# A change to a kernel

A Trainium2 kernel in raw Bass. Each change is traced through the code before it is run; then its result is given, and at the end why.

## The inputs

From the reference program:

~~~python
kernel_name = 'mk_rec_standalone_d1_rec_r8_88d6e7'
~~~

The reference program's inputs, by name, type and shape:

~~~text
r_visual: float32 [2048, 256]
r_user_id: int32 [2048]
r_hour: int32 [2048]
r_scale: float32 [2048, 1]
r_gender: int32 [2048]
r_age: int32 [2048]
r_attribute: int32 [2048]
L0_rec_user_emb: float32 [125000, 64]
L0_rec_hour_emb: float32 [24, 64]
L0_rec_gender_emb: float32 [2, 64]
L0_rec_age_emb: float32 [8, 64]
L0_rec_attr_emb: float32 [40, 64]
L0_rec_visu_w: float32 [64, 256]
L0_rec_visu_b: float32 [64]
L0_rec_fm_w: float32 [2, 125074]
L0_rec_fm_b: float32 [2]
L0_rec_w1: float32 [512, 384]
L0_rec_b1: float32 [512]
L0_rec_w2: float32 [512, 512]
L0_rec_b2: float32 [512]
L0_rec_w3: float32 [2, 512]
L0_rec_b3: float32 [2]
~~~

## The kernel

This version passes the check below. Parts that the changes do not touch are left out, as marked.

~~~python
import concourse.bass as bass
from concourse import mybir
from contextlib import ExitStack
P = 128
ROWS = 2048
GROUP = 256
TILES_PER_GROUP = GROUP // P
GROUPS = ROWS // GROUP
TILES = ROWS // P
EMB = 64
VIS = 256
HIDDEN = 512
HALF = HIDDEN // 2
KT = HIDDEN // P
FIELD_SIZES = (24, 2, 8, 40)
LOOKUP = sum(FIELD_SIZES)
BIAS_ROWS = 2
ROWS_A = LOOKUP + BIAS_ROWS
ROWS_B = LOOKUP - FIELD_SIZES[0]
USERS = 125000
VOCAB = USERS + LOOKUP
TAB_COLS = 2 * EMB + 4
SMALL = 4
REST_COLS = EMB + SMALL
FM_COLS = TAB_COLS + REST_COLS
ALONE = TILES - 2
FOLD_COLS = 2 * P
EARLY_COLS = FOLD_COLS + 3
VISW_COLS = 2 * EMB + 1
ADDED_TILES = 2
def rec_program(nc, visual, user_ids, lookup_inputs, scale_cols, user_emb, fm_user, hidden1_w, fold_w,
# ... lines 32 to 36 left out
    ALU = mybir.AluOpType
    ACT = mybir.ActivationFunctionType
    ctx = ExitStack()
    with ctx:
        def sb(name, shape, dt=fp32):
            return ctx.enter_context(nc.sbuf_tensor(name, shape, dt))
        def pb(name, shape, dt=fp32):
            return ctx.enter_context(nc.psum_tensor(name, shape, dt))
        def sem(name):
            return ctx.enter_context(nc.semaphore(name))
        def r(ap):
            return ap.bitcast(fp32r)
# ... lines 49 to 59 left out
        visb = visw_in[:, 2 * EMB:VISW_COLS]
        ident = sb("ident", [P, P])
# ... lines 62 to 85 left out
        user_rows = sb("user_rows", [P, TILES, EMB])
# ... lines 87 to 94 left out
        xa_hi = sb("xa_hi", [P, 2, GROUP])
        xa_lo = sb("xa_lo", [P, 2, GROUP])
# ... lines 97 to 127 left out
        ps_xa = pb("ps_xa", [P, 512])
        ps_h = [pb(f"ps_h{j}", [P, 2, GROUP]) for j in range(2)]
        ps_fm = pb("ps_fm", [P, 512])
        ps_l2 = [pb(f"ps_l2_{j}", [P, HIDDEN]) for j in range(4)]
        ids_in = sem("ids_in")
        early_in = sem("early_in")
        fold_in = sem("fold_in")
        bias_in = sem("bias_in")
        visw_in_done = sem("visw_in_done")
        ident_in = sem("ident_in")
        tab_in = sem("tab_in")
        lookups_in = [sem(f"lookups_in{g}") for g in range(GROUPS)]
        visual_in = [sem(f"visual_in{g}") for g in range(GROUPS)]
        w1_in = sem("w1_in")
        w2_in = [sem(f"w2_in{k}") for k in range(KT)]
        out_rows_in = sem("out_rows_in")
        scale_c_in = sem("scale_c_in")
        user_in = [sem(f"user_in{g}") for g in range(GROUPS)]
        fm_rows_in = sem("fm_rows_in")
        out_done = sem("out_done")
        dve_step = sem("dve_step")
        act_step = sem("act_step")
        emb_idx_ready = sem("emb_idx_ready")
        fm_idx_ready = sem("fm_idx_ready")
        tables_tanh = sem("tables_tanh")
        fold_done = sem("fold_done")
        fold_hi_done = sem("fold_hi_done")
        fold_lo_done = sem("fold_lo_done")
        w1_hi_done = sem("w1_hi_done")
        w1_lo_done = sem("w1_lo_done")
        w2_hi_done = [sem(f"w2_hi_done{k}") for k in range(KT)]
        w2_lo_done = [sem(f"w2_lo_done{k}") for k in range(KT)]
        tab_signed = sem("tab_signed")
        tab_done = sem("tab_done")
# ... lines 162 to 173 left out
        vis_lo_done = sem("vis_lo_done")
        vis_ready = sem("vis_ready")
        vis_rest_done = sem("vis_rest_done")
        vis_summed = sem("vis_summed")
        xa_ready = sem("xa_ready")
        xa_hi_done = sem("xa_hi_done")
        xa_lo_done = sem("xa_lo_done")
        h_ready = sem("h_ready")
        first_ready = sem("first_ready")
# ... lines 183 to 206 left out
        def tiles(g):
            return slice(g * TILES_PER_GROUP, (g + 1) * TILES_PER_GROUP)
        def codes(g):
            return lookup_in[:, g, 0, :]
        def scales(g):
            return lookup_in[:, g, 1, :].bitcast(fp32)
        def fold_bank(half):
            return (ps_fm, ps_l2[2])[half][:, 0:HALF]
        def xa_bank(g):
            return ps_fm if g == 1 else ps_xa
        def inputs_of(g):
            return xa_bank(g)[:, GROUP:2 * GROUP]
        def first_bank(m):
            return ps_h[m][:, 0, :] if m < 2 else ps_l2[3][:, (m - 2) * GROUP:(m - 1) * GROUP]
        def first_part(n):
            return (ps_h[n][:, 0, :], slice(n, n + 1)) if n < 2 else (ps_l2[3][:], slice(2, 4))
        def last_half(half):
            return ps_l2[(3, 0)[half]][:, half * HALF:(half + 1) * HALF]
        block = ctx.enter_context(nc.Block())
        @block.sync
        def _(sp):
            def group_in(g):
                sp.dma_start(vis_in[:, g], visual[:, g]).then_inc(visual_in[g], 16)
                sp.dma_start(lookup_in[:, g], lookup_inputs[:, g]).then_inc(lookups_in[g], 16)
            def w2_chunk(k):
                sp.dma_start(w2_raw[:, k, :], w2[:, k, :]).then_inc(w2_in[k], 16)
            sp.dma_start(ids[:], user_ids).then_inc(ids_in, 16)
            sp.dma_start(early[:], early_in_dram).then_inc(early_in, 16)
            sp.dma_start(fold_w_sb[:], fold_w).then_inc(fold_in, 16)
            sp.dma_start(visw_in[:], visu_w).then_inc(visw_in_done, 16)
            group_in(0)
            sp.dma_start(w1_raw[:], hidden1_w).then_inc(w1_in, 16)
            sp.dma_start(ident[:], identity).then_inc(ident_in, 16)
            sp.dma_start(vis_in[:, 1], visual[:, 1]).then_inc(visual_in[1], 16)
            w2_chunk(0)
            w2_chunk(1)
            w2_chunk(2)
            w2_chunk(3)
            sp.dma_start(lookup_in[:, 1], lookup_inputs[:, 1]).then_inc(lookups_in[1], 16)
            sp.dma_start(tab[:], lookup_tables).then_inc(tab_in, 16)
            sp.dma_start(scale_c[:], scale_cols).then_inc(scale_c_in, 16)
            sp.dma_start(out_b[:], out_rows.rearrange("(a j) n -> a j n", a=1)
                         .to_broadcast([P, 3, HIDDEN])).then_inc(out_rows_in, 16)
            for g in range(2, GROUPS):
                group_in(g)
            sp.wait_ge(probs_done, 3)
            sp.dma_start(out, probs[:]).then_inc(out_done, 16)
            sp.wait_ge(out_done, 16)
        @block.gpsimd
        def _(pool):
            def gather_users(lo, hi):
                for t in range(lo, hi):
                    nc.gpsimd.indirect_dma_start(
                        out=user_rows[:, t, :], out_offset=None, in_=user_emb,
                        in_offset=bass.IndirectOffsetOnAxis(ap=emb_idx[:, t:t + 1], axis=0),
                    ).then_inc(user_in[t // TILES_PER_GROUP], 16)
            nc.gpsimd.memset(fold_bias[:], 0.0).then_inc(bias_zeroed, 1)
            pool.wait_ge(emb_idx_ready, 1)
            gather_users(0, 4)
            pool.wait_ge(w2_in[KT - 1], 16)
            gather_users(4, TILES)
            pool.wait_ge(fm_idx_ready, 1)
            for t in range(TILES):
                nc.gpsimd.indirect_dma_start(
                    out=fm_rows[:, t, :], out_offset=None, in_=fm_user,
                    in_offset=bass.IndirectOffsetOnAxis(ap=fm_idx[:, t:t + 1], axis=0),
                ).then_inc(fm_rows_in, 16)
            for g in range(GROUPS):
                pool.wait_ge(user_in[g], 16 * TILES_PER_GROUP)
                pool.wait_ge(fm_face_done, g + 1)
                nc.gpsimd.tensor_tensor(out=fm_rest[:, tiles(g), :], in0=fm_small[:, tiles(g), SMALL:SMALL + EMB],
                                        in1=user_rows[:, tiles(g), :], op=ALU.add).then_inc(users_added, 1)
                pool.wait_ge(users_added, g + 1)
                pool.wait_ge(fm_taken, g + 1)
                nc.gpsimd.tensor_tensor(out=fm_total[:, tiles(g), :], in0=fm_sum[:, tiles(g), :],
                                        in1=fm_rest[:, tiles(g), :], op=ALU.add).then_inc(totals_ready, 1)
            both = lambda x: x.rearrange("p (t a) -> p t a", a=1).to_broadcast([P, ALONE, 2])
            pool.wait_ge(dots_done, ALONE)
            pool.wait_ge(base_done, 1)
            nc.gpsimd.tensor_tensor(out=logits[:], in0=mlp[:, 0:ALONE, :], in1=base[:, 0:ALONE, :],
                                    op=ALU.add).then_inc(early_logits, 1)
            pool.wait_ge(early_top, 1)
            nc.gpsimd.tensor_tensor(out=shifted[:], in0=logits[:], in1=both(top[:]),
                                    op=ALU.subtract).then_inc(logits_shifted, 1)
            pool.wait_ge(exp_done, 1)
            nc.gpsimd.tensor_tensor(out=denom[:, 0:ALONE], in0=expd[:, 0:ALONE, 0], in1=expd[:, 0:ALONE, 1],
                                    op=ALU.add).then_inc(early_sums, 1)
            pool.wait_ge(early_inv, 1)
            nc.gpsimd.tensor_tensor(out=probs[:, 0:ALONE, :], in0=expd[:, 0:ALONE, :], in1=both(inv[:, 0:ALONE]),
                                    op=ALU.mult).then_inc(probs_done, 1)
        @block.scalar
        def _(act):
            def round_scale(g, parity):
                act.wait_ge(lookups_in[g], 16)
                if g >= 2:
                    act.wait_ge(scale_merged, g - 1)
                nc.scalar.activation(scale_signed[:, parity, :].bitcast(fp32r), scales(g), ACT.Copy,
                                     scale=sign_of).then_inc(scale_rounded, 1)
            def visual_hi(g, parity):
                act.wait_ge(visual_in[g], 16)
                nc.scalar.activation(r(vis_hi[:, parity, :, :]), vis_in[:, g], ACT.Copy).then_inc(vis_hi_done, 1)
            def projection_rest(g):
                act.wait_ge(vis_ready, g + 1)
                if g >= 1:
                    act.wait_ge(vis_summed, g)
                nc.scalar.activation(vis_rest[EMB:P, :], xa_bank(g)[0:EMB, 0:GROUP],
                                     ACT.Copy).then_inc(vis_rest_done, 1)
            def inputs_hi(g, parity):
                act.wait_ge(xa_ready, g + 1)
                act.wait_ge(vis_summed, g + 1)
                nc.scalar.activation(r(xa_hi[:, parity, :]), inputs_of(g), ACT.Identity,
                                     bias=visb).then_inc(xa_hi_done, 1)
            def fm_scale(g, parity):
                act.wait_ge(fm_ready, g + 1)
                ps = ps_fm[:, 0:TILES_PER_GROUP * FM_COLS].rearrange("p (t c) -> p t c", c=FM_COLS)
                nc.scalar.activation(fm_small[:, tiles(g), :], ps[:, :, 2 * EMB:FM_COLS], ACT.Copy)
                for t in range(TILES_PER_GROUP):
                    tile = g * TILES_PER_GROUP + t
                    last = nc.scalar.activation(face_scaled[:, parity, t, :], ps[:, t, 0:EMB], ACT.Copy,
                                                scale=scale_c[:, tile:tile + 1])
                last.then_inc(fm_face_done, 1)
            def user_norms(g):
                act.wait_ge(user_in[g], 16 * TILES_PER_GROUP)
                for t in range(g * TILES_PER_GROUP, (g + 1) * TILES_PER_GROUP):
                    last = nc.scalar.activation(norm_out[:, t, :], user_rows[:, t, :], ACT.Square,
                                                accum_out=user_norm[:, t:t + 1])
                last.then_inc(user_norm_done, 1)
            def total_norms(g):
                act.wait_ge(totals_ready, g + 1)
                for t in range(g * TILES_PER_GROUP, (g + 1) * TILES_PER_GROUP):
                    last = nc.scalar.activation(total_out[:, t, :], fm_total[:, t, :], ACT.Square,
                                                accum_out=sum_sq[:, t:t + 1])
                last.then_inc(sum_sq_done, 1)
            def hidden_hi(g, parity, j):
                act.wait_ge(h_ready, (g - 1) * 2 + j + 1)
                nc.scalar.activation(r(h_hi[:, parity, 2 * j:2 * j + 2, :]), ps_h[j][:],
                                     ACT.Relu).then_inc(h_hi_done, 1)
            def first_hi(n):
                bank, ks = first_part(n)
                act.wait_ge(first_ready, n + 1)
                nc.scalar.activation(r(h_hi[:, 0, ks, :]).rearrange("p k r -> p (k r)"), bank,
                                     ACT.Relu).then_inc(first_hi_done, 1)
            def seed(tile):
                if tile >= 4:
                    act.wait_ge(dots_done, tile - 3)
                elif tile == 2:
                    act.wait_ge(fold_lo_done, 2)
                else:
                    act.wait_ge(first_lo_done, 3)
                nc.scalar.activation(ps_l2[tile % 4][:], b2_b, ACT.Copy).then_inc(l2_seeded, 1)
            def fold_half_hi(half):
                act.wait_ge(fold_done, half + 1)
                hc = slice(half * HALF, (half + 1) * HALF)
                nc.scalar.activation(r(fold_hi[:, hc]), fold_bank(half), ACT.Copy).then_inc(fold_hi_done, 1)
            def w2_split(k):
                act.wait_ge(w2_in[k], 16)
                nc.scalar.activation(r(w2_hi[:, k, :]), w2_raw[:, k, :], ACT.Copy).then_inc(w2_hi_done[k], 1)
            act.wait_ge(bias_zeroed, 1)
            nc.scalar.dma_start(fold_bias[LOOKUP:LOOKUP + 1, :], bias1).then_inc(bias_in, 16)
            act.wait_ge(early_in, 16)
            nc.scalar.activation(fold_t[EMB:P, 0, :], fold_t[EMB:P, 0, :], ACT.Tanh)
            nc.scalar.activation(fold_t[:, 1, :], fold_t[:, 1, :], ACT.Tanh).then_inc(tables_tanh, 1)
            act.wait_ge(visw_in_done, 16)
            nc.scalar.activation(r(visw_hi), visw, ACT.Copy).then_inc(visw_hi_done, 1)
            fold_half_hi(0)
            visual_hi(0, 0)
            round_scale(0, 0)
            fold_half_hi(1)
            projection_rest(0)
            act.wait_ge(w1_in, 16)
            nc.scalar.activation(r(w1_hi[:]), w1_raw[:], ACT.Copy).then_inc(w1_hi_done, 1)
            visual_hi(1, 1)
            inputs_hi(0, 0)
            w2_split(0)
            first_hi(0)
            first_hi(1)
            w2_split(1)
            first_hi(2)
            w2_split(2)
            w2_split(3)
            projection_rest(1)
            round_scale(1, 1)
            inputs_hi(1, 1)
            act.wait_ge(tab_in, 16)
            nc.scalar.activation(tab[:, 0:EMB], tab[:, 0:EMB], ACT.Tanh).then_inc(act_step, 1)
            act.wait_ge(act_step, 1)
            nc.scalar.activation(norm_sink[:, 0, :], tab[0:ROWS_A, EMB:2 * EMB], ACT.Square,
                                 accum_out=tab[0:ROWS_A, 2 * EMB + 2:2 * EMB + 3])
            nc.scalar.activation(norm_sink[:, 1, :], tab[0:ROWS_A, 0:EMB], ACT.Square,
                                 accum_out=tab[0:ROWS_A, 2 * EMB + 3:2 * EMB + 4]).then_inc(act_step, 1)
            act.wait_ge(act_step, 2)
            nc.scalar.activation(r(tab_all[:, 0:TAB_COLS]), tab[:], ACT.Copy, scale=sign_of).then_inc(tab_signed, 1)
            visual_hi(2, 0)
            act.wait_ge(out_rows_in, 16)
            seed(2)
            hidden_hi(1, 1, 0)
# ... lines 403 to 407 left out
            for g in range(1, GROUPS - 2):
                parity = g % 2
                inputs_hi(g + 1, 1 - parity)
                visual_hi(g + 2, parity)
                round_scale(g + 2, parity)
                if g == 1:
                    act.wait_ge(scale_c_in, 16)
                    fm_scale(0, 0)
                else:
                    if g == 2:
                        seed(6)
# ... lines 419 to 443 left out
            total_norms(GROUPS - 1)
            act.wait_ge(logits_shifted, 1)
            nc.scalar.activation(expd[:, 0:ALONE, :], shifted[:], ACT.Exp).then_inc(exp_done, 1)
            for n in range(2):
                act.wait_ge(alone_low, n + 1)
                nc.scalar.activation(expd[:, ALONE + n, :], negated[:, n, :], ACT.Exp, bias=lowest[:, n:n + 1],
                                     scale=-1.0, accum_out=denom[:, ALONE + n:ALONE + n + 1]).then_inc(alone_exp, 1)
        @block.vector
        def _(dve):
            linked = [0]
            def link(ins):
                linked[0] += 1
                ins.then_inc(dve_step, 1)
                dve.wait_ge(dve_step, linked[0])
            def merge_scale(g, parity):
                dve.wait_ge(scale_rounded, g + 1)
                nc.vector.scalar_tensor_tensor(out=scale_part[:, parity, :], in0=scales(g), scalar=rest_of,
                                               in1=scale_signed[:, parity, :], op0=ALU.mult,
                                               op1=ALU.add).then_inc(scale_merged, 1)
            def plain_hot(g, parity):
                nc.vector.tensor_scalar(r(hot[:, parity, :]), codes(g), code_of, None,
                                        ALU.is_equal).then_inc(plain_ready, 1)
            def scaled_hot(g, parity):
                dve.wait_ge(scale_merged, g + 1)
                nc.vector.scalar_tensor_tensor(out=r(hot_scaled[:, parity, :]), in0=codes(g), scalar=code_of,
                                               in1=scale_part[:, parity, :], op0=ALU.is_equal,
                                               op1=ALU.mult).then_inc(hots_ready, 1)
            def make_hots(g, parity):
                merge_scale(g, parity)
                plain_hot(g, parity)
                scaled_hot(g, parity)
            def visual_lo(g, parity):
                dve.wait_ge(vis_hi_done, g + 1)
                nc.vector.tensor_tensor(r(vis_lo[:, parity, :, :]), vis_in[:, g], vis_hi[:, parity, :, :],
                                        ALU.subtract).then_inc(vis_lo_done, 1)
            def sum_projection(g):
                dve.wait_ge(vis_rest_done, g + 1)
                nc.vector.tensor_tensor(out=inputs_of(g)[EMB:P, :], in0=xa_bank(g)[EMB:P, 0:GROUP],
                                        in1=vis_rest[EMB:P, :], op=ALU.add).then_inc(vis_summed, 1)
            def inputs_lo(g, parity):
                dve.wait_ge(xa_hi_done, g + 1)
                nc.vector.scalar_tensor_tensor(out=r(xa_lo[:, parity, :]), in0=inputs_of(g), scalar=visb,
                                               in1=xa_hi[:, parity, :], op0=ALU.add,
                                               op1=ALU.subtract).then_inc(xa_lo_done, 1)
            def hidden_lo(g, parity, j):
                dve.wait_ge(h_hi_done, (g - 1) * 2 + j + 1)
                nc.vector.scalar_tensor_tensor(out=r(h_lo[:, parity, 2 * j:2 * j + 2, :]), in0=ps_h[j][:],
                                               scalar=0.0, in1=h_hi[:, parity, 2 * j:2 * j + 2, :],
                                               op0=ALU.max, op1=ALU.subtract).then_inc(h_lo_done, 1)
            def first_lo(n):
                bank, ks = first_part(n)
                dve.wait_ge(first_hi_done, n + 1)
                nc.vector.scalar_tensor_tensor(out=r(h_lo[:, 0, ks, :]).rearrange("p k r -> p (k r)"), in0=bank,
                                               scalar=0.0, in1=h_hi[:, 0, ks, :].rearrange("p k r -> p (k r)"),
                                               op0=ALU.max, op1=ALU.subtract).then_inc(first_lo_done, 1)
            def fm_take(g, parity):
                dve.wait_ge(fm_face_done, g + 1)
                ps = ps_fm[:, 0:TILES_PER_GROUP * FM_COLS].rearrange("p (t c) -> p t c", c=FM_COLS)
                nc.vector.tensor_tensor(out=fm_sum[:, tiles(g), :], in0=ps[:, :, EMB:2 * EMB],
                                        in1=face_scaled[:, parity, :, :], op=ALU.add).then_inc(fm_taken, 1)
            def output_dots(tile):
                dve.wait_ge(l2_ready, tile + 1)
                rows = ps_l2[tile % 4][:]
                if tile < ADDED_TILES:
                    link(nc.vector.tensor_tensor(out=hidden2[:, tile, :], in0=rows, in1=b2_b, op=ALU.add))
                    rows = hidden2[:, tile, :]
                nc.vector.scalar_tensor_tensor(
                    out=dot_sink[:, tile % 4, :], in0=rows, scalar=0.0, in1=w3_diff[:], op0=ALU.max, op1=ALU.mult,
                    accum_out=mlp[:, tile, 0:1]).then_inc(dots_done, 1)
            def fold_half_lo(half):
                dve.wait_ge(fold_hi_done, half + 1)
                hc = slice(half * HALF, (half + 1) * HALF)
                nc.vector.tensor_tensor(r(fold_lo[:, hc]), fold_bank(half), fold_hi[:, hc],
                                        ALU.subtract).then_inc(fold_lo_done, 1)
            def w2_rest(k):
                dve.wait_ge(w2_hi_done[k], 1)
                nc.vector.tensor_tensor(r(w2_lo[:, k, :]), w2_raw[:, k, :], w2_hi[:, k, :],
                                        ALU.subtract).then_inc(w2_lo_done[k], 1)
            nc.vector.memset(warm[:], 0.0).then_inc(warm_zeroed, 1)
            nc.vector.memset(mlp[:], 0.0)
            nc.vector.memset(half_dots[:], 0.0)
            dve.wait_ge(ids_in, 16)
            for n, (size, idx, ready) in enumerate(((USERS, emb_idx, emb_idx_ready), (VOCAB, fm_idx, fm_idx_ready))):
                link(nc.vector.tensor_scalar(id_neg[:, n, :], ids[:], 0.0, float(size), ALU.is_lt, ALU.mult))
                link(nc.vector.tensor_tensor(id_wrap[:, n, :], id_neg[:, n, :], ids[:], ALU.add))
                nc.vector.tensor_scalar(idx[:], id_wrap[:, n, :], 0.0, float(size - 1), ALU.max,
                                        ALU.min).then_inc(ready, 1)
            dve.wait_ge(fold_marked, 1)
            dve.wait_ge(bias_in, 16)
            for half in range(2):
                nc.vector.tensor_copy(out=fold_bank(half),
                                      in_=fold_bias[:, half * HALF:(half + 1) * HALF]).then_inc(fold_seeded, 1)
            dve.wait_ge(visw_hi_done, 1)
            nc.vector.tensor_tensor(r(visw_lo), visw, visw_hi,
                                    ALU.subtract).then_inc(visw_lo_done, 1)
            fold_half_lo(0)
            visual_lo(0, 0)
            merge_scale(0, 0)
            scaled_hot(0, 0)
            fold_half_lo(1)
            sum_projection(0)
            dve.wait_ge(w1_hi_done, 1)
            nc.vector.tensor_tensor(r(w1_lo[:]), w1_raw[:], w1_hi[:], ALU.subtract).then_inc(w1_lo_done, 1)
            visual_lo(1, 1)
            inputs_lo(0, 0)
            w2_rest(0)
            first_lo(0)
            first_lo(1)
            w2_rest(1)
            first_lo(2)
            w2_rest(2)
            w2_rest(3)
            sum_projection(1)
            merge_scale(1, 1)
            scaled_hot(1, 1)
            inputs_lo(1, 1)
            plain_hot(0, 0)
            plain_hot(1, 1)
            visual_lo(2, 0)
            dve.wait_ge(tab_signed, 1)
            nc.vector.scalar_tensor_tensor(out=r(tab_all[:, 0:EMB]), in0=tab[:, 0:EMB], scalar=rest_of,
                                           in1=tab_all[:, 0:EMB], op0=ALU.mult, op1=ALU.add).then_inc(tab_done, 1)
            nc.vector.tensor_tensor(r(tab_all[:, TAB_COLS:FM_COLS]), tab[:, EMB:TAB_COLS],
                                    tab_all[:, EMB:TAB_COLS], ALU.subtract).then_inc(tab_done, 1)
            hidden_lo(1, 1, 0)
            hidden_lo(1, 1, 1)
# ... lines 570 to 572 left out
            for g in range(1, GROUPS - 2):
                parity = g % 2
                inputs_lo(g + 1, 1 - parity)
                if g == 1:
                    dve.wait_ge(out_rows_in, 16)
                    link(nc.vector.tensor_tensor(w3_diff[:], w3_b[:, 0, :], w3_b[:, 1, :], ALU.subtract))
                    visual_lo(3, 1)
                    fm_take(0, 0)
                    plain_hot(2, 0)
                    output_dots(0)
                    output_dots(1)
                else:
                    output_dots(2 * g)
                    visual_lo(g + 2, parity)
# ... lines 587 to 615 left out
            dve.wait_ge(sum_sq_done, GROUPS)
            link(nc.vector.tensor_tensor(norms[:, 3, :], sum_sq[:], norms[:, 2, :], ALU.subtract))
            for j in range(2):
                last = nc.vector.scalar_tensor_tensor(out=base[:, :, j], in0=norms[:, 3, :], scalar=0.5,
                                                      in1=base_lin[:, :, j], op0=ALU.mult, op1=ALU.add)
            last.then_inc(base_done, 1)
            output_dots(TILES - 3)
            def alone_shift(n, added):
                link(nc.vector.scalar_tensor_tensor(out=negated[:, n, :], in0=mlp[:, ALONE + n, :], scalar=-1.0,
                                                    in1=added, op0=ALU.mult, op1=ALU.subtract))
                nc.vector.tensor_tensor(lowest[:, n:n + 1], negated[:, n, 0:1], negated[:, n, 1:2],
                                        ALU.min).then_inc(alone_low, 1)
            def alone_probs(n):
                dve.wait_ge(alone_exp, n + 1)
                link(nc.vector.reciprocal(inv[:, ALONE + n:ALONE + n + 1], denom[:, ALONE + n:ALONE + n + 1]))
                nc.vector.tensor_scalar(probs[:, ALONE + n, :], expd[:, ALONE + n, :],
                                        inv[:, ALONE + n:ALONE + n + 1], None,
                                        ALU.mult).then_inc(probs_done, 1)
# ... lines 634 to 638 left out
            for half in range(2):
                hc = slice(half * HALF, (half + 1) * HALF)
                if half:
                    dve.wait_ge(early_sums, 1)
                    nc.vector.reciprocal(inv[:, 0:ALONE], denom[:, 0:ALONE]).then_inc(early_inv, 1)
                    dve.wait_ge(half_done, 1)
                    link(nc.vector.tensor_tensor(last_base[:], base[:, TILES - 1, :], half_dots[:], ALU.add))
                dve.wait_ge(l2_ready, TILES - 1 + half + 1)
                nc.vector.scalar_tensor_tensor(
                    out=dot_sink[:, 3, hc], in0=last_half(half), scalar=0.0, in1=w3_diff[:, hc],
                    op0=ALU.max, op1=ALU.mult,
                    accum_out=(mlp[:, TILES - 1, 0:1] if half else half_dots[:, 0:1])).then_inc(half_done, 1)
            dve.wait_ge(half_done, 2)
            alone_shift(1, last_base[:])
            alone_probs(0)
            alone_probs(1)
        @block.tensor
        def _(pe):
            def project(g, parity):
                passes = [(x, k) for x in (vis_hi, vis_lo) for k in range(2)]
                for n, (x, k) in enumerate(passes):
                    if n == 0:
                        pe.wait_ge(vis_hi_done, g + 1)
                    elif n == 2:
                        pe.wait_ge(vis_lo_done, g + 1)
                    last = nc.tensor.matmul(xa_bank(g)[:, 0:GROUP], r(visw_both[:, k, :]), r(x[:, parity, k, :]),
                                            start=(n == 0), stop=(n == len(passes) - 1))
                last.then_inc(vis_ready, 1)
            def transpose_users(g):
                pe.wait_ge(user_in[g], 16 * TILES_PER_GROUP)
                pe.wait_ge(vis_rest_done, g + 1)
                for t in range(TILES_PER_GROUP):
                    last = nc.tensor.matmul(inputs_of(g)[0:EMB, t * P:(t + 1) * P],
                                            user_rows[:, g * TILES_PER_GROUP + t, :], ident[:],
                                            start=True, stop=True, is_transpose=True)
                last.then_inc(xa_ready, 1)
            def layer1_tables(m, parity, start=True):
                o = ps_h[m // 2][:, m % 2, :]
                mc = slice(m * P, (m + 1) * P)
                nc.tensor.matmul(o, r(fold_hi[:, mc]), r(hot_scaled[:, parity, :]), start=start, stop=False)
                nc.tensor.matmul(o, r(fold_lo[0:ROWS_A, mc]), r(hot_scaled[0:ROWS_A, parity, :]),
                                 start=False, stop=False)
            def layer1_hi(m, parity):
                o = ps_h[m // 2][:, m % 2, :]
                mc = slice(m * P, (m + 1) * P)
                nc.tensor.matmul(o, r(w1_hi[:, mc]), r(xa_hi[:, parity, :]), start=False, stop=False)
                nc.tensor.matmul(o, r(w1_lo[:, mc]), r(xa_hi[:, parity, :]), start=False, stop=False)
            def layer1_lo(m, parity, stop=True):
                last = nc.tensor.matmul(ps_h[m // 2][:, m % 2, :], r(w1_hi[:, m * P:(m + 1) * P]),
                                        r(xa_lo[:, parity, :]), start=False, stop=stop)
                if m % 2 == 1:
                    last.then_inc(h_ready, 1)
            def layer1(g, parity):
                pe.wait_ge(hots_ready, g + 1)
                pe.wait_ge(xa_lo_done, g + 1)
                for m in range(KT):
                    layer1_tables(m, parity)
                    layer1_hi(m, parity)
                    layer1_lo(m, parity)
            def lookups(g, parity):
                pe.wait_ge(plain_ready, g + 1)
                if g >= 1:
                    pe.wait_ge(fm_taken, g)
                for t in range(TILES_PER_GROUP):
                    o = ps_fm[:, t * FM_COLS:(t + 1) * FM_COLS]
                    h = r(hot[:, parity, t * P:(t + 1) * P])
                    last = nc.tensor.matmul(o, h, r(tab_all[:]), start=True, stop=True)
                last.then_inc(fm_ready, 1)
            def layer2(g, parity, t, users=None):
                tile = 2 * g + t
                if tile >= ADDED_TILES:
                    pe.wait_ge(l2_seeded, tile - ADDED_TILES + 1)
                o = ps_l2[tile % 4][:]
                tc = slice(t * P, (t + 1) * P)
                for k in range(KT):
                    if t == 0 and k % 2 == 0:
                        pe.wait_ge(h_lo_done, (g - 1) * 2 + k // 2 + 1)
                    hi = r(h_hi[:, parity, k, tc])
                    nc.tensor.matmul(o, hi, r(w2_hi[:, k, :]), start=(k == 0 and tile < ADDED_TILES), stop=False,
                                     skip_group_check=True)
                    nc.tensor.matmul(o, hi, r(w2_lo[:, k, :]), start=False, stop=False, skip_group_check=True)
                    last = nc.tensor.matmul(o, r(h_lo[:, parity, k, tc]), r(w2_hi[:, k, :]), start=False,
                                            stop=(k == KT - 1), skip_group_check=True)
                    if k == 0 and users is not None:
                        transpose_users(users)
                last.then_inc(l2_ready, 1)
            def first_layer2():
                for k in range(KT):
                    part = min(k, 2) + 1
                    pe.wait_ge(first_hi_done, part)
                    pe.wait_ge(w2_hi_done[k], 1)
                    for t in range(TILES_PER_GROUP):
                        nc.tensor.matmul(ps_l2[t][:], r(h_hi[:, 0, k, t * P:(t + 1) * P]), r(w2_hi[:, k, :]),
                                         start=(k == 0), stop=False)
                    pe.wait_ge(first_lo_done, part)
                    for t in range(TILES_PER_GROUP):
                        nc.tensor.matmul(ps_l2[t][:], r(h_lo[:, 0, k, t * P:(t + 1) * P]), r(w2_hi[:, k, :]),
                                         start=False, stop=False)
                transpose_users(1)
                for k in range(KT):
                    pe.wait_ge(w2_lo_done[k], 1)
                    for t in range(TILES_PER_GROUP):
                        last = nc.tensor.matmul(ps_l2[t][:], r(h_hi[:, 0, k, t * P:(t + 1) * P]), r(w2_lo[:, k, :]),
                                                start=False, stop=(k == KT - 1))
                        if k == KT - 1:
                            last.then_inc(l2_ready, 1)
            def last_layer2(half):
                pe.wait_ge(l2_seeded, TILES - ADDED_TILES + half)
                hc = slice(half * HALF, (half + 1) * HALF)
                tc = slice(P, 2 * P)
                o = last_half(half)
                for k in range(KT):
                    hi = r(h_hi[:, 1, k, tc])
                    nc.tensor.matmul(o, hi, r(w2_hi[:, k, hc]), start=False, stop=False, skip_group_check=True)
                    nc.tensor.matmul(o, hi, r(w2_lo[:, k, hc]), start=False, stop=False, skip_group_check=True)
                    last = nc.tensor.matmul(o, r(h_lo[:, 1, k, tc]), r(w2_hi[:, k, hc]), start=False,
                                            stop=(k == KT - 1), skip_group_check=True)
                last.then_inc(l2_ready, 1)
            def keep_warm(count, bank):
                for _ in range(count):
                    last = nc.tensor.matmul(bank, warm[:, 0:P], warm[:], start=True, stop=True)
                return last
            pe.wait_ge(warm_zeroed, 1)
            keep_warm(1, ps_fm[:])
            keep_warm(1, ps_l2[2][:]).then_inc(fold_marked, 1)
            keep_warm(8, ps_l2[3][:])
            pe.wait_ge(fold_seeded, 2)
            pe.wait_ge(tables_tanh, 1)
            pe.wait_ge(fold_in, 16)
            for half in range(2):
                hc = slice(half * HALF, (half + 1) * HALF)
                for n in range(2):
                    last = nc.tensor.matmul(fold_bank(half), fold_t[:, n, :], fold_w_sb[:, n, hc], start=False,
                                            stop=(n == 1), skip_group_check=True)
                last.then_inc(fold_done, 1)
            keep_warm(3, ps_l2[0][:])
            pe.wait_ge(visw_lo_done, 1)
            project(0, 0)
            keep_warm(2, ps_l2[0][:])
            pe.wait_ge(hots_ready, 1)
            for m in range(KT):
                pe.wait_ge(fold_lo_done, m // 2 + 1)
                nc.tensor.matmul(first_bank(m), r(fold_hi[:, m * P:(m + 1) * P]), r(hot_scaled[:, 0, :]),
                                 start=(m < 3), stop=False)
                nc.tensor.matmul(first_bank(m), r(fold_lo[0:ROWS_A, m * P:(m + 1) * P]),
                                 r(hot_scaled[0:ROWS_A, 0, :]), start=False, stop=False)
            pe.wait_ge(ident_in, 16)
            transpose_users(0)
            project(1, 1)
            pe.wait_ge(w1_lo_done, 1)
            pe.wait_ge(xa_hi_done, 1)
            for m in range(2):
                nc.tensor.matmul(first_bank(m), r(w1_hi[:, m * P:(m + 1) * P]), r(xa_hi[:, 0, :]), start=False,
                                 stop=False)
                nc.tensor.matmul(first_bank(m), r(w1_lo[:, m * P:(m + 1) * P]), r(xa_hi[:, 0, :]), start=False,
                                 stop=False)
            pe.wait_ge(xa_lo_done, 1)
            for m in range(KT):
                if m >= 2:
                    nc.tensor.matmul(first_bank(m), r(w1_hi[:, m * P:(m + 1) * P]), r(xa_hi[:, 0, :]), start=False,
                                     stop=False)
                    nc.tensor.matmul(first_bank(m), r(w1_lo[:, m * P:(m + 1) * P]), r(xa_hi[:, 0, :]), start=False,
                                     stop=False)
                last = nc.tensor.matmul(first_bank(m), r(w1_hi[:, m * P:(m + 1) * P]), r(xa_lo[:, 0, :]),
                                        start=False, stop=(m != 2))
                if m != 2:
                    last.then_inc(first_ready, 1)
            first_layer2()
            layer1(1, 1)
            project(2, 0)
            for g in range(1, GROUPS - 2):
                parity = g % 2
                layer2(g, parity, 0, users=(2 if g == 1 else None))
                if g == 1:
                    pe.wait_ge(tab_done, 2)
                    lookups(0, 0)
                else:
                    lookups(g, parity)
                layer1(g + 1, 1 - parity)
                project(g + 2, parity)
                if g == 1:
                    lookups(1, 1)
# ... lines 821 to 830 left out
def kernel(r_visual, r_user_id, r_hour, r_scale, r_gender, r_age, r_attribute, L0_rec_user_emb,
# ... lines 832 to 899 left out
    aps = [nc.dram_tensor(name, a.shape, mybir.dt.from_np(a.dtype), kind="ExternalInput").ap()
           for name, a in arrays.items()]
    out = nc.dram_tensor("out", (P, TILES, 2), mybir.dt.float32, kind="ExternalOutput").ap()
# ... lines 903 to 906 left out
~~~

## The check

Each version is built for the chip and then run in the instruction-level simulator with its race detector on. The run must end, and the outputs must be finite and agree with the reference within bounds. A version can fail by a data race, a semaphore race, a deadlock, NaN or inf, wrong values, a read of memory that it has not written, or a refusal by the build. The simulator fills memory that was never written with NaN and refuses most reads of bytes that still belong to an earlier tile.

## Change 1, to the kernel above

~~~diff
--- before.py
+++ after.py
@@ -143,6 +143,8 @@
         out_rows_in = sem("out_rows_in")
         scale_c_in = sem("scale_c_in")
         user_in = [sem(f"user_in{g}") for g in range(GROUPS)]
+        first_user_in = sem("first_user_in")
+        first_xa_ready = sem("first_xa_ready")
         fm_rows_in = sem("fm_rows_in")
         out_done = sem("out_done")
         dve_step = sem("dve_step")
@@ -259,7 +261,7 @@
                     nc.gpsimd.indirect_dma_start(
                         out=user_rows[:, t, :], out_offset=None, in_=user_emb,
                         in_offset=bass.IndirectOffsetOnAxis(ap=emb_idx[:, t:t + 1], axis=0),
-                    ).then_inc(user_in[t // TILES_PER_GROUP], 16)
+                    ).then_inc(first_user_in if t == 0 else user_in[t // TILES_PER_GROUP], 16)
             nc.gpsimd.memset(fold_bias[:], 0.0).then_inc(bias_zeroed, 1)
             pool.wait_ge(emb_idx_ready, 1)
             gather_users(0, 4)
@@ -272,7 +274,11 @@
                     in_offset=bass.IndirectOffsetOnAxis(ap=fm_idx[:, t:t + 1], axis=0),
                 ).then_inc(fm_rows_in, 16)
             for g in range(GROUPS):
-                pool.wait_ge(user_in[g], 16 * TILES_PER_GROUP)
+                if g == 0:
+                    pool.wait_ge(first_user_in, 16)
+                    pool.wait_ge(user_in[0], 16)
+                else:
+                    pool.wait_ge(user_in[g], 16 * TILES_PER_GROUP)
                 pool.wait_ge(fm_face_done, g + 1)
                 nc.gpsimd.tensor_tensor(out=fm_rest[:, tiles(g), :], in0=fm_small[:, tiles(g), SMALL:SMALL + EMB],
                                         in1=user_rows[:, tiles(g), :], op=ALU.add).then_inc(users_added, 1)
@@ -312,9 +318,15 @@
                 nc.scalar.activation(vis_rest[EMB:P, :], xa_bank(g)[0:EMB, 0:GROUP],
                                      ACT.Copy).then_inc(vis_rest_done, 1)
             def inputs_hi(g, parity):
-                act.wait_ge(xa_ready, g + 1)
+                act.wait_ge(xa_ready, g)
                 act.wait_ge(vis_summed, g + 1)
                 nc.scalar.activation(r(xa_hi[:, parity, :]), inputs_of(g), ACT.Identity,
+                                     bias=visb).then_inc(xa_hi_done, 1)
+            def first_inputs_hi(t):
+                tc = slice(t * P, (t + 1) * P)
+                act.wait_ge(first_xa_ready, t + 1)
+                act.wait_ge(vis_summed, 1)
+                nc.scalar.activation(r(xa_hi[:, 0, tc]), inputs_of(0)[:, tc], ACT.Identity,
                                      bias=visb).then_inc(xa_hi_done, 1)
             def fm_scale(g, parity):
                 act.wait_ge(fm_ready, g + 1)
@@ -326,7 +338,11 @@
                                                 scale=scale_c[:, tile:tile + 1])
                 last.then_inc(fm_face_done, 1)
             def user_norms(g):
-                act.wait_ge(user_in[g], 16 * TILES_PER_GROUP)
+                if g == 0:
+                    act.wait_ge(first_user_in, 16)
+                    act.wait_ge(user_in[0], 16)
+                else:
+                    act.wait_ge(user_in[g], 16 * TILES_PER_GROUP)
                 for t in range(g * TILES_PER_GROUP, (g + 1) * TILES_PER_GROUP):
                     last = nc.scalar.activation(norm_out[:, t, :], user_rows[:, t, :], ACT.Square,
                                                 accum_out=user_norm[:, t:t + 1])
@@ -376,7 +392,8 @@
             act.wait_ge(w1_in, 16)
             nc.scalar.activation(r(w1_hi[:]), w1_raw[:], ACT.Copy).then_inc(w1_hi_done, 1)
             visual_hi(1, 1)
-            inputs_hi(0, 0)
+            first_inputs_hi(0)
+            first_inputs_hi(1)
             w2_split(0)
             first_hi(0)
             first_hi(1)
@@ -481,9 +498,15 @@
                 nc.vector.tensor_tensor(out=inputs_of(g)[EMB:P, :], in0=xa_bank(g)[EMB:P, 0:GROUP],
                                         in1=vis_rest[EMB:P, :], op=ALU.add).then_inc(vis_summed, 1)
             def inputs_lo(g, parity):
-                dve.wait_ge(xa_hi_done, g + 1)
+                dve.wait_ge(xa_hi_done, g + 2)
                 nc.vector.scalar_tensor_tensor(out=r(xa_lo[:, parity, :]), in0=inputs_of(g), scalar=visb,
                                                in1=xa_hi[:, parity, :], op0=ALU.add,
+                                               op1=ALU.subtract).then_inc(xa_lo_done, 1)
+            def first_inputs_lo(t):
+                tc = slice(t * P, (t + 1) * P)
+                dve.wait_ge(xa_hi_done, t + 1)
+                nc.vector.scalar_tensor_tensor(out=r(xa_lo[:, 0, tc]), in0=inputs_of(0)[:, tc], scalar=visb,
+                                               in1=xa_hi[:, 0, tc], op0=ALU.add,
                                                op1=ALU.subtract).then_inc(xa_lo_done, 1)
             def hidden_lo(g, parity, j):
                 dve.wait_ge(h_hi_done, (g - 1) * 2 + j + 1)
@@ -545,7 +568,8 @@
             dve.wait_ge(w1_hi_done, 1)
             nc.vector.tensor_tensor(r(w1_lo[:]), w1_raw[:], w1_hi[:], ALU.subtract).then_inc(w1_lo_done, 1)
             visual_lo(1, 1)
-            inputs_lo(0, 0)
+            first_inputs_lo(0)
+            first_inputs_lo(1)
             w2_rest(0)
             first_lo(0)
             first_lo(1)
@@ -654,16 +678,22 @@
             alone_probs(1)
         @block.tensor
         def _(pe):
-            def project(g, parity):
+            def project(g, parity, part=range(4)):
                 passes = [(x, k) for x in (vis_hi, vis_lo) for k in range(2)]
-                for n, (x, k) in enumerate(passes):
+                for n, (x, k) in list(enumerate(passes))[part[0]:part[-1] + 1]:
                     if n == 0:
                         pe.wait_ge(vis_hi_done, g + 1)
                     elif n == 2:
                         pe.wait_ge(vis_lo_done, g + 1)
                     last = nc.tensor.matmul(xa_bank(g)[:, 0:GROUP], r(visw_both[:, k, :]), r(x[:, parity, k, :]),
                                             start=(n == 0), stop=(n == len(passes) - 1))
-                last.then_inc(vis_ready, 1)
+                if part[-1] == len(passes) - 1:
+                    last.then_inc(vis_ready, 1)
+            def first_transpose(t):
+                pe.wait_ge((first_user_in, user_in[0])[t], 16)
+                pe.wait_ge(vis_rest_done, 1)
+                nc.tensor.matmul(inputs_of(0)[0:EMB, t * P:(t + 1) * P], user_rows[:, t, :], ident[:],
+                                 start=True, stop=True, is_transpose=True).then_inc(first_xa_ready, 1)
             def transpose_users(g):
                 pe.wait_ge(user_in[g], 16 * TILES_PER_GROUP)
                 pe.wait_ge(vis_rest_done, g + 1)
@@ -690,7 +720,7 @@
                     last.then_inc(h_ready, 1)
             def layer1(g, parity):
                 pe.wait_ge(hots_ready, g + 1)
-                pe.wait_ge(xa_lo_done, g + 1)
+                pe.wait_ge(xa_lo_done, g + 2)
                 for m in range(KT):
                     layer1_tables(m, parity)
                     layer1_hi(m, parity)
@@ -783,16 +813,18 @@
                 nc.tensor.matmul(first_bank(m), r(fold_lo[0:ROWS_A, m * P:(m + 1) * P]),
                                  r(hot_scaled[0:ROWS_A, 0, :]), start=False, stop=False)
             pe.wait_ge(ident_in, 16)
-            transpose_users(0)
-            project(1, 1)
+            first_transpose(0)
+            project(1, 1, range(0, 2))
+            first_transpose(1)
+            project(1, 1, range(2, 4))
             pe.wait_ge(w1_lo_done, 1)
-            pe.wait_ge(xa_hi_done, 1)
+            pe.wait_ge(xa_hi_done, 2)
             for m in range(2):
                 nc.tensor.matmul(first_bank(m), r(w1_hi[:, m * P:(m + 1) * P]), r(xa_hi[:, 0, :]), start=False,
                                  stop=False)
                 nc.tensor.matmul(first_bank(m), r(w1_lo[:, m * P:(m + 1) * P]), r(xa_hi[:, 0, :]), start=False,
                                  stop=False)
-            pe.wait_ge(xa_lo_done, 1)
+            pe.wait_ge(xa_lo_done, 2)
             for m in range(KT):
                 if m >= 2:
                     nc.tensor.matmul(first_bank(m), r(w1_hi[:, m * P:(m + 1) * P]), r(xa_hi[:, 0, :]), start=False,
~~~

### Trace

1. Hunks in order.
 - Two new semaphores, `first_user_in` and `first_xa_ready`.
 - The gather of tile 0 increments `first_user_in` and no longer `user_in[0]`.
 - The GpSimd group loop waits on both semaphores for g = 0.
 - `inputs_hi` waits `xa_ready >= g`; new `first_inputs_hi(t)` reads `ps_xa` columns 256+128t to 383+128t and writes `xa_hi[:, 0, tc]`.
 - `user_norms` has a split wait for g = 0.
 - ScalarE calls `first_inputs_hi(0)` and `(1)` in place of `inputs_hi(0, 0)`.
 - `inputs_lo` waits `xa_hi_done >= g + 2`; new `first_inputs_lo(t)` does the same columns into `xa_lo`.
 - VectorE calls both halves.
 - `project` takes a `part`; new `first_transpose(t)`.
 - `layer1` waits `xa_lo_done >= g + 2`.
 - TensorE order becomes transpose 0, half of `project(1, 1)`, transpose 1, the other half; the following waits go from 1 to 2.

2. Gather counts. `gather_users(0, 4)` runs t = 0 to 3. Tile 0 brings `first_user_in` to 16, tile 1 brings `user_in[0]` to 16, tiles 2 and 3 bring `user_in[1]` to 32. Later groups get 32 each. Can any printed wait still ask for 32 on `user_in[0]`? The GpSimd loop and `user_norms` have a g = 0 branch, and `transpose_users` is now called in the printed code with 1 (`first_layer2`) and 2 (`users=2`). None asks. Each of `first_user_in` and `user_in[0]` now has a single DMA behind it, so 16 means that all its data has landed. This is better separated than the former shared 32.

3. Renumbered compute counters. `xa_hi_done` takes 1 and 2 from the two first halves, then 3 from `inputs_hi(1, 1)`. `inputs_lo(1, 1)` waits 1 + 2 = 3. For g = 4 the count is 6, and the wait is 6. For g = 7 it is 9 and 9. `xa_lo_done` follows the same numbers: `layer1(1, 1)` waits 3. `xa_ready` is no longer incremented for group 0, so group 1 gives 1, and `inputs_hi(1)` waits 1; group 2 gives 2 and waits 2. All increments of each come from one engine in queue order. The off-by-one suspicion closes on `act.wait_ge(xa_ready, g)` and `dve.wait_ge(xa_hi_done, g + 2)`. Some tail lines (821 to 830 and others) are left out, so direct uses there cannot be seen.

4. `project(1, 1, range(0, 2))` takes passes 0 and 1, with the wait on `vis_hi_done >= 2`. `range(2, 4)` takes passes 2 and 3, with the wait on `vis_lo_done >= 2`. `part[-1]` is 1 and then 3, so `vis_ready` rises once. Between them, `first_transpose(1)` writes `ps_xa`, whereas this group's accumulation lies in `ps_fm` because `xa_bank(1)` is `ps_fm`. The transpose's `start=True` clears bits in `ps_xa` only. The open sum survives. Default calls use `range(4)` and keep the former behaviour.

5. Deadlock? ScalarE issues `visual_hi(1, 1)` before `first_inputs_hi(0)`, and VectorE issues `visual_lo(1, 1)` before `first_inputs_lo(0)`. TensorE needs `vis_hi_done` 2 for the first project half and `vis_lo_done` 2 for the second; neither lies behind the new waits. `first_xa_ready` reaches 2 without any `xa_hi_done`. No cycle appears.

6. Operands and values. Each transpose writes 64 partitions by 128 columns of fp32, as one trip of the former loop did. The ScalarE halves use the same `visb` bias. `xa_hi[:, 0, :]` is written in two disjoint halves, and TensorE waits for 2 before reading all 256. `vis_summed >= 1` covers partitions 64 to 127, written by `sum_projection(0)`. So the bytes read by each half have been written: for half 0 by transpose 0, for half 1 by transpose 1.

7. Bank use between the engines. `inputs_of(0)` is `ps_xa[:, 256:512]`, and `ps_xa` is `[P, 512]` fp32: 2048 bytes per partition, exactly one bank. Can TensorE write it while ScalarE reads it? After transpose 0, `first_xa_ready` is 1, and ScalarE passes `act.wait_ge(first_xa_ready, t + 1)` with t = 0 (once `vis_summed` is 1) and reads partitions 0 to 127, columns 256 to 383. TensorE then issues two project matmuls and `first_transpose(1)`, whose waits are `user_in[0] >= 16` and `vis_rest_done >= 1`. Neither follows from the ScalarE read. It writes partitions 0 to 63, columns 384 to 511, of the same bank.

8. Are disjoint columns enough? The Trainium skill's PSUM page says that two engines on one bank and 32-partition quadrant at the same time collide even at disjoint columns, and that the hardware does not arbitrate. Quadrants 0 and 1 are in both accesses. The former code avoided this: both transposes preceded the single `xa_ready`, and `sum_projection`, which may run beside the transposes, touches only partitions 64 to 127.

9. Can TensorE order rescue it? The project matmuls between delay the write a little, but no semaphore from ScalarE enters. A late tile-1 gather lets the read finish first; a gather already landed does not. Either order is admitted by the code.

10. VectorE against ScalarE. After the first half `xa_hi_done` is 1, and `first_inputs_lo(0)` reads `ps_xa` columns 256 to 383 on all partitions. At that moment ScalarE may go on with `first_inputs_hi(1)`, which waits only `first_xa_ready >= 2` and `vis_summed >= 1`, and reads columns 384 to 511 of the same bank. Nothing orders the two. The same page counts two reads as a collision. `first_transpose(1)` is also unordered against `first_inputs_lo(0)`.

11. Later reuse of the bank: `project(2, 0)` comes after `layer1(1, 1)`, which waits `xa_lo_done >= 3`, so it is ordered behind all the half reads.

12. Weighing: counters, values and progress close. What stays open is `ps_xa`, shared without order by TensorE's second transpose, ScalarE's halves and VectorE's halves. The missing order holds on every schedule, though an actual overlap depends on timing. The forecast is a PSUM bank conflict, reported as a data race; the remaining doubt is whether the detector looks by bank or by bytes, as by bytes the accesses are disjoint.

Verdict before the run: it fails with a data race (chance of passing: 21 in 100).

### Result

The version failed with a data race.

~~~text
PsumBankConflict: PSUM bank conflict (core 0): Activation READ(ps_xa) and the earlier PE WRITE(ps_xa) both use PSUM bank 0, partitions 0-31, and nothing orders them: the earlier instruction is PE instruction #35 and engine Activation is only synchronized with PE instructions through #32.
Prior Instruction I-830 :  PE Matmult wait:S[vis_rest_done]>=1 out=[dt.float32@ps_xa_set+384:[[512, 64], [1, 128]]] in=[dt.float32@ident_set:[[128, 128], [1, 128]], dt.float32@user_rows_set+64:[[1024, 128], [1, 64]]] start_tensor_calc=True stop_tensor_calc=True is_transpose=True tile_size=(128, 64) tile_position=(0, 0)  update:S[first_xa_ready]++1
Current Instruction I-269 : ACT Activation wait:S[vis_summed]>=1 out=[dt.float32r@xa_hi_set:[[512, 128], [1, 128]]] in=[dt.float32@ps_xa_set+256:[[512, 128], [1, 128]], dt.float32@visw_in_set+128:[[129, 128], [1, 1]], 1, 0] func=ActivationFunctionType.Identity  update:S[xa_hi_done]++1
~~~

## Trying a fix

Steps 7 and 8 found this: Activation's I-269, the first half read at ps_xa+256, is synchronized with PE only through #32, while PE #35, I-830, writes ps_xa+384 in bank 0. Step 10 adds the two unordered VectorE pairs. Waiting for `xa_lo_done` 1 before `first_transpose(1)` orders all of them.

~~~diff
--- before.py
+++ after.py
@@ -816,4 +816,5 @@
             first_transpose(0)
             project(1, 1, range(0, 2))
+            pe.wait_ge(xa_lo_done, 1)
             first_transpose(1)
             project(1, 1, range(2, 4))
~~~

`first_inputs_lo(0)` follows `first_inputs_hi(0)` through `xa_hi_done`, so count 1 ends both reads before the second transpose. `first_inputs_hi(1)` waits for that transpose, which also separates it from the first VectorE half. The new risk is a cycle, but count 1 needs only the first transpose, `vis_summed` 1 and work queued before it, none of it behind the new wait. The left-out tail, with its renumbered counters, keeps some doubt. Chance of passing: 88 in 100.

The patched version passed the check.

The run confirms that the one added wait lets the kernel end with right outputs under the race detector; the patched version was not run on a chip. The patch cures the fault. It keeps both halves and the first transpose's independence from the tile 1 gather. It gives up the overlap of the second transpose with the first half's reads, and the second half of `project(1, 1)` queues behind the new wait.

## Why change 1 failed

The deciding rule is the Trainium skill's PSUM page: two engines in one bank and quadrant at once collide even at disjoint columns, with an error and wrong data. A chip would be harmed whenever the two overlap. Before change 1, both transposes preceded the one `xa_ready`, and the single `inputs_lo(0, 0)` waited for the single ScalarE read through `xa_hi_done`.

The trace in hindsight. The forecast was right. Steps 7 and 8 decided it. Step 9 is false in "no semaphore from ScalarE enters": the half project waits `vis_hi_done` and the transpose waits `vis_rest_done`, both incremented by ScalarE. Those increments come before the read, so they do not order it, and the conclusion stands. The result settles step 12's doubt, since the checker looks by bank. Step 10's further pairs were not reported; in the patched version the same wait orders `first_inputs_lo(0)` before `first_transpose(1)`, and hence before `first_inputs_hi(1)`. Step 3 rightly marked the left-out tail lines.

To carry over. When a change splits a PSUM producer and consumer into column halves of one bank, check that every two accesses by different engines to one bank and quadrant are ordered one way or the other, two reads included; disjoint columns in a shared quadrant do not separate them.
